# A change to a kernel

A Trainium2 kernel in raw Bass. Each change is traced through the code before it is run; then its result is given, and at the end why.

## The inputs

From the reference program:

~~~python
kernel_name = 'mk_perceiver_d1_seqx_r8_2a6f53'
~~~

The reference program's inputs, by name, type and shape:

~~~text
x: float32 [32, 64, 256]
ctx_2048: float32 [32, 1601, 256]
mask_BxS2_bk0: bool [32, 1601]
L0_attn_in_proj_w: float32 [1344, 256]
L0_attn_conv_w: float32 [768, 1, 4]
L0_attn_conv_b: float32 [768]
L0_attn_dt_bias: float32 [64]
L0_attn_A_log: float32 [64]
L0_attn_D: float32 [64]
L0_attn_norm_w: float32 [512]
L0_attn_out_proj_w: float32 [256, 512]
L0_ffn_gate_weight: float32 [32, 256]
L0_ffn_gate_up_proj: float32 [32, 192, 256]
L0_ffn_down_proj: float32 [32, 256, 96]
~~~

## The kernel

This version passes the check below. Parts that the changes do not touch are left out, as marked.

~~~python
from contextlib import ExitStack
import concourse.bass as bass
from concourse import mybir
F32 = mybir.dt.float32
I32 = mybir.dt.int32
U32 = mybir.dt.uint32
U8 = mybir.dt.uint8
ALU = mybir.AluOpType
ACT = mybir.ActivationFunctionType
AX = mybir.AxisListType
P = 128
D = 256
KD = D // P
B, SEQ, CTX = 32, 64, 1601
TOK = B * SEQ
TILES = TOK // P
TB = P // SEQ
CHUNKS = -(-CTX // P)
LAST = CHUNKS - 1
LAST_ROWS = CTX - LAST * P
INTER, STATE, HEADS, HD, TAPS = 512, 128, 64, 8, 4
CONV = INTER + 2 * STATE
CB = CONV // P
IB = INTER // P
PROJ = INTER + CONV + HEADS
LEVELS = (32, 16, 8, 4, 2, 1)
NL = len(LEVELS)
EXPERTS, TOP, EI, KEEP = 32, 8, 96, 0.8
GE = 4
GROUPS = EXPERTS // GE
GW = GE * EI
HB = GW // P
# ... lines 33 to 39 stand in the diff
        def sem(name):
            return stack.enter_context(nc.semaphore(name))
        fresh = []
        def loop_sem(name):
            fresh.append(sem(name))
            return fresh[-1]
        def start_loop_sems(eng):
            for s in fresh:
                eng.sem_inc(s, 1)
            fresh.clear()
        bank = [stack.enter_context(nc.psum_tensor(f"bank{n}", [P, 512], F32)) for n in range(8)]
        ident = sb("ident", [P, P])
        ones = sb("ones", [P, P])
        level_sum = sb("level_sum", [P, NL, P])
        level_mask = sb("level_mask", [P, NL, P])
        expert_no = sb("expert_no", [P, EXPERTS, TOP])
        minus_half = sb("minus_half", [P, TILES])
        w_in_sb = sb("w_in_sb", [P, KD, PROJ])
        w_out_sb = sb("w_out_sb", [P, IB, D])
        w_router_sb = sb("w_router_sb", [P, KD, EXPERTS])
        conv_w_sb = sb("conv_w_sb", [P, CB, TAPS])
        conv_b_sb = sb("conv_b_sb", [P, CB])
        dt_bias_sb = sb("dt_bias_sb", [P, HEADS])
        neg_a = sb("neg_a", [P, HEADS])
        half_d = sb("half_d", [P, HEADS])
        norm_sb = sb("norm_sb", [P, IB])
        x_all = sb("x_all", [P, TILES, D])
        xt_all = sb("xt_all", [P, TILES, D])
        dt_all = sb("dt_all", [P, TILES, HEADS])
        adt_all = sb("adt_all", [P, TILES, HEADS])
        comb_all = sb("comb_all", [P, TILES, EXPERTS])
        xn = sb("xn", [P, D])
        xt = sb("xt", [P, KD, P])
        stats = sb("stats", [P, 6])
        moments = sb("moments", [P, 2])
        var_eps = sb("var_eps", [P, 1])
        rstd = sb("rstd", [P, 1])
        phase = stack.enter_context(ExitStack())
        def tmp(name, shape, dt=F32):
            return phase.enter_context(nc.sbuf_tensor(name, shape, dt))
        CW = TB * D + TB * (D + 1)
        chunks = tmp("chunks", [P, 2, CHUNKS, CW])
        ctx_t_sb = [[chunks[:, p, c, 0:TB * D].rearrange("p (b k m) -> p b k m", b=TB, k=KD)
                     for c in range(CHUNKS)] for p in range(2)]
        ctx_sb = [[chunks[:, p, c, TB * D:CW].rearrange("p (b d) -> p b d", b=TB)
                   for c in range(CHUNKS)] for p in range(2)]
        mask_u8 = tmp("mask_u8", [P, CHUNKS, B], U8)
# ... lines 87 to 134 stand in the diff
        rows_ready = loop_sem("rows_ready")
# ... lines 136 to 141 stand in the diff
        ln2_stats = loop_sem("ln2_stats")
        ln2_moments = loop_sem("ln2_moments")
        ln2_var = loop_sem("ln2_var")
        ln2_rstd = loop_sem("ln2_rstd")
        ln2_normed = loop_sem("ln2_normed")
        ln2_turned = loop_sem("ln2_turned")
# ... lines 148 to 159 stand in the diff
                start_loop_sems(sp)
# ... lines 161 to 189 stand in the diff
                pool.memset(ones[:], 1.0).then_inc(ones_set, 1)
                pool.memset(minus_half[:], -0.5).then_inc(half_set, 1)
                for p in range(2):
                    for c in range(CHUNKS):
                        last = pool.memset(ctx_sb[p][c][:, :, D:D + 1], 1.0)
                last.then_inc(ones_col, 1)
                pool.wait_ge(half_set, 1)
                pool.wait_ge(ln1_step, 3)
                pool.tensor_tensor(rstd1[:], var1[:], minus_half[:], ALU.pow).then_inc(ln1_rstd, 1)
                with pool.Fori(0, TILES) as t:
                    pool.wait_ge(ln2_var, after(t + 1))
                    pool.tensor_tensor(rstd[:], var_eps[:], minus_half[:, 0:1], ALU.pow).then_inc(ln2_rstd, 1)
                    pool.wait_ge(ln2_ready, after(t + 1))
                    pool.tensor_copy(xt_all[:, t, :], xt[:].rearrange("p k m -> p (k m)")).then_inc(xt_kept, 1)
# ... lines 204 to 218 stand in the diff
                last.then_inc(ln1_step, 1)
                dve.wait_ge(ln1_step, 1)
                for t in range(TILES):
                    last = dve.bn_aggr(moments1[:, t, :], stats1[:, t, :])
                last.then_inc(ln1_step, 1)
# ... lines 224 to 406 stand in the diff
        phase = stack.enter_context(ExitStack())
        step_abs = tmp("step_abs", [P, TILES * HEADS])
        step_exp = tmp("step_exp", [P, TILES * HEADS])
        step_log = tmp("step_log", [P, TILES * HEADS])
        z_abs = sem("z_abs")
        z_exp = sem("z_exp")
        z_log = sem("z_log")
        a_exp = sem("a_exp")
        step_done = sem("step_done")
        gu_loaded = sem("gu_loaded")
        down_loaded = sem("down_loaded")
        dt_flat = dt_all[:].rearrange("p t h -> p (t h)")
        conv = tmp("conv", [P, CB, P])
        conv_tanh = tmp("conv_tanh", [P, CB, P])
        act2 = tmp("act2", [P, CB, P])
        decay = tmp("decay", [P, NL, HEADS])
# ... lines 423 to 425 left out
        own = tmp("own", [P, HEADS])
# ... lines 427 to 434 left out
        y_sum = tmp("y_sum", [P, 1])
# ... lines 436 to 512 left out
        xr_kept = sem("xr_kept")
# ... lines 514 to 516 left out
        with nc.Block() as block:
            @block.sync
            def _(sp):
                start_loop_sems(sp)
        with nc.Block() as block:
            @block.sync
            def _(sp):
                for n, e in enumerate(range(0, EXPERTS, 8)):
                    sp.dma_start(w_gu_sb[:, :, e:e + 8, :],
                                 w_gu.rearrange("(k p) e f -> p k e f", p=P)[:, :, e:e + 8, :]).then_inc(gu_loaded, 16)
                sp.dma_start(w_down_sb[:], w_down.rearrange("(n p) d -> p n d", p=P)).then_inc(down_loaded, 16)
            @block.scalar
            def _(act):
                act.activation(neg_a[:], neg_a[:], ACT.Exp).then_inc(a_exp, 1)
                act.activation(step_abs[:], dt_flat, ACT.Abs).then_inc(z_abs, 1)
                act.wait_ge(z_abs, 1)
# ... lines 533 to 538 stand in the diff
                    act.copy(xs[:].rearrange("p k m -> p (k m)"), xt_all[:, t, :]).then_inc(xs_ready, 1)
                    act.wait_ge(conv_projected, after(t + 1))
                    act.wait_ge(conv_acted, after(t))
                    for m in CONV_ORDER:
                        act.activation(conv[:, m, :], ps_conv_block(m), ACT.Identity, bias=conv_b_sb[:, m:m + 1],
                                       scale=conv_w_sb[:, m, TAPS - 1:TAPS]).then_inc(conv_first, 1)
                    act.wait_ge(decay_summed, after(t + 1))
                    act.activation(decay[:], ps_decay, ACT.Exp).then_inc(decay_ready, 1)
                    act.wait_ge(conv_step, after((t + 1) * (TAPS - 1) * CB))
                    act.activation(conv_tanh[:], conv[:], ACT.Tanh, scale=0.5).then_inc(conv_tanhed, 1)
                    act.wait_ge(gate_projected, after(t + 1))
                    act.activation(gate_tanh[:], ps_gate[:], ACT.Tanh, scale=0.5).then_inc(gate_tanhed, 1)
                    act.wait_ge(y_gated_ready, after(t + 1))
                    act.activation(y_square[:], y_gated[:], ACT.Square, accum_out=y_sum[:]).then_inc(y_summed, 1)
                    act.wait_ge(y_turned, after(t + 1))
                    act.copy(yt[:], ps_yt).then_inc(yt_ready, 1)
                    act.wait_ge(ln3_turned, after(t + 1))
                    act.copy(xr[:], ps_x3).then_inc(xr_ready, 1)
                    act.wait_ge(xr_ready, after(t + 1))
                    waited(act)
                    act.copy(xt_all[:, t, :], xr[:].rearrange("p k m -> p (k m)")).then_inc(xr_kept, 1)
                    act.wait_ge(router_step, after(t * ROUTER_STEPS + 1))
                    act.activation(r_exp[:], ps_logit, ACT.Exp, bias=r_max[:, 0:1], accum_out=r_sum[:]
                                   ).then_inc(r_exped, 1)
            @block.gpsimd
            def _(pool):
                with pool.Fori(0, TILES) as t:
                    pool.wait_ge(decay_ready, after(t + 1))
                    pool.wait_ge(xdt_ready, after(t + 1))
                    for j in range(NL - 1):
                        pool.tensor_tensor(by_head(xdec[:, j, :]), by_head(xdt[:]), spread(decay[:, j, :]),
                                           ALU.mult).then_inc(xdec_ready, 1)
# ... lines 571 to 693 left out
            def _(pe):
                pe.wait_ge(step_done, 6 + IB)
                with pe.Fori(0, TILES) as t:
# ... lines 697 to 699 left out
                    for m in range(CB):
                        for k in range(KD):
                            last = pe.matmul(ps_conv_block(m), w_in_sb[:, k, INTER + m * P:INTER + (m + 1) * P],
# ... lines 703 to 705 left out
                    for k in range(KD):
                        last = pe.matmul(ps_gate[:], xs[:, k, :], w_in_sb[:, k, 0:INTER],
# ... lines 708 to 710 left out
                    for j in range(NL):
                        last = pe.matmul(ps_decay[:, j, :], level_sum[:, j, :], adt_all[:, t, :],
# ... lines 713 to 716 left out
                    for m in range(IB):
                        last = pe.transpose(ps_x[:, m * P:(m + 1) * P], act2[:, m, :], ident[:])
# ... lines 719 to 732 left out
                    for m in range(IB):
                        last = pe.transpose(ps_yt[:, m, :], y_gated[:, m * P:(m + 1) * P], ident[:])
                    last.then_inc(y_turned, 1)
                    pe.wait_ge(yt_ready, after(t + 1))
                    for m in range(IB):
                        last = pe.matmul(ps_mix, yt[:, m, :], w_out_sb[:, m, :], start=(m == 0), stop=(m == IB - 1))
                    last.then_inc(mixed, 1)
                    pe.wait_ge(ln3_normed, after(t + 1))
                    for k in range(KD):
                        last = pe.transpose(ps_x3[:, k, :], xn[:, k * P:(k + 1) * P], ident[:])
                    last.then_inc(ln3_turned, 1)
                    pe.wait_ge(xr_ready, after(t + 1))
                    for k in range(KD):
                        last = pe.matmul(ps_logit, xr[:, k, :], w_router_sb[:, k, :], start=(k == 0), stop=(k == KD - 1))
                    last.then_inc(routed, 1)
# ... lines 748 to 750 left out
        gate = tmp("gate", [P, 2, GW])
# ... lines 752 to 754 left out
        ps_gate_e = [bank[0][:, 0:GW], bank[1][:, 0:GW]]
        ps_up_e = [bank[2][:, 0:GW], bank[3][:, 0:GW]]
        ps_ht = [bank[4][:, 0:GW], bank[5][:, 0:GW]]
        ps_y = bank[6][:, 0:D]
# ... lines 759 to 765 left out
        downed = sem("downed")
        summed = loop_sem("summed")
        added = loop_sem("added")
        stored = sem("stored")
        with nc.Block() as block:
            @block.sync
            def _(sp):
                start_loop_sems(sp)
        with nc.Block() as block:
            @block.sync
            def _(sp):
                out_v = out.rearrange("(t p) d -> t p d", p=P)
                with sp.Fori(0, TILES) as t:
                    sp.wait_ge(added, after(t + 1))
                    sp.dma_start(out_v[t], x_all[:, t, :]).then_inc(stored, 16)
# ... lines 781 to 786 stand in the diff
                    act.copy(xe[:].rearrange("p k m -> p (k m)"), xt_all[:, t, :]).then_inc(xe_ready, 1)
                    for g in range(GROUPS + 1):
                        if g < GROUPS:
                            act.wait_ge(gu_projected, after(t * GROUPS + g + 1))
                            act.activation(gate[:, g % 2, :], ps_gate_e[g % 2], ACT.Silu).then_inc(gate_silued, 1)
                        if g >= 1:
                            act.wait_ge(h_turned, after(t * GROUPS + g))
                            act.copy(ht[:, (g - 1) % 2, :], ps_ht[(g - 1) % 2]).then_inc(ht_ready, 1)
            @block.gpsimd
            def _(pool):
                with pool.Fori(0, TILES) as t:
                    for g in range(GROUPS):
                        pool.wait_ge(up_gated, after(t * GROUPS + g + 1))
                        pool.tensor_tensor(hidden[:, g % 2, :].rearrange("p (e f) -> p e f", e=GE),
                                           up_gate[:, g % 2, :].rearrange("p (e f) -> p e f", e=GE),
                                           comb_all[:, t, g * GE:(g + 1) * GE].unsqueeze(2).broadcast_to([P, GE, EI]),
                                           ALU.mult).then_inc(weighted, 1)
            @block.vector
            def _(dve):
                with dve.Fori(0, TILES) as t:
                    for g in range(GROUPS):
# ... lines 808 to 810 left out
                        dve.tensor_tensor(up_gate[:, g % 2, :], gate[:, g % 2, :], ps_up_e[g % 2], ALU.mult
                                          ).then_inc(up_gated, 1)
                    dve.wait_ge(summed, after(t + 1))
                    dve.tensor_tensor(x_all[:, t, :], ps_y, x_all[:, t, :], ALU.add).then_inc(added, 1)
            @block.tensor
            def _(pe):
                pe.wait_ge(gu_loaded, 64)
                pe.wait_ge(down_loaded, 16)
                with pe.Fori(0, TILES) as t:
                    def project(g):
# ... lines 821 to 824 left out
                        for ps, f in ((ps_gate_e, 0), (ps_up_e, EI)):
                            for k in range(KD):
                                last = pe.matmul(ps[g % 2].rearrange("p (e f) -> p e f", e=GE), xe[:, k, :],
# ... lines 828 to 830 left out
                    def turn(g):
                        pe.wait_ge(weighted, after(t * GROUPS + g + 1))
                        for m in range(HB):
                            last = pe.transpose(ps_ht[g % 2][:, m * P:(m + 1) * P],
                                                hidden[:, g % 2, m * P:(m + 1) * P], ident[:])
                        last.then_inc(h_turned, 1)
                    def down(g):
# ... lines 838 to 840 left out
                        for m in range(HB):
                            last = pe.matmul(ps_y, ht[:, g % 2, m * P:(m + 1) * P], w_down_sb[:, g * HB + m, :],
# ... lines 843 to 851 left out
def after(n):
    return n + 1
# ... lines 854 to 856 left out
def level_constants():
    import numpy as np
    at = np.arange(P)
    total = np.zeros((P, NL, P), np.float32)
    mask = np.zeros((P, NL, P), np.float32)
    for j, half in enumerate(LEVELS):
# ... lines 863 to 867 left out
        after = same & second[None, :] & (k > middle[None, :]) & (k <= tok)
        before = same & ~second[None, :] & (k > tok) & (k <= middle[None, :])
        total[:, j, :] = after | before
        mask[:, j, :] = 0.25 * (same & ~second[:, None] & second[None, :])
    return total, mask
def kernel(x, ctx_2048, mask_BxS2_bk0, L0_attn_in_proj_w, L0_attn_conv_w, L0_attn_conv_b, L0_attn_dt_bias,
           L0_attn_A_log, L0_attn_D, L0_attn_norm_w, L0_attn_out_proj_w, L0_ffn_gate_weight,
           L0_ffn_gate_up_proj, L0_ffn_down_proj):
    import numpy as np
    import concourse.bacc as bacc
    from concourse.bass_utils import run_bass_kernel_spmd
    a = np.asarray
    total, mask = level_constants()
    ctx = a(ctx_2048).reshape(TILES, TB, CTX, D)
    arrays = {
        "x": a(x).reshape(TOK, D),
        "ctx": ctx,
        "ctx_t": ctx.transpose(0, 1, 3, 2),
        "mask_t": a(mask_BxS2_bk0).T,
        "w_in": a(L0_attn_in_proj_w).T,
        "conv_w": a(L0_attn_conv_w).reshape(CONV, TAPS),
        "conv_b": a(L0_attn_conv_b).reshape(CB, P).T,
        "dt_bias": np.broadcast_to(a(L0_attn_dt_bias), (P, HEADS)),
        "a_log": np.broadcast_to(a(L0_attn_A_log), (P, HEADS)),
        "skip_d": np.broadcast_to(a(L0_attn_D), (P, HEADS)),
        "norm_w": a(L0_attn_norm_w).reshape(IB, P).T,
        "w_out": a(L0_attn_out_proj_w).T,
# ... lines 895 to 900 stand in the diff
        "c_expert": np.broadcast_to(np.arange(EXPERTS, dtype=np.float32)[None, :, None], (P, EXPERTS, TOP)),
    }
    arrays = {f"in_{k}": np.ascontiguousarray(v) for k, v in arrays.items()}
    nc = bacc.Bacc("TRN2", target_bir_lowering=False, num_devices=1)
    args = [nc.dram_tensor(k, v.shape, mybir.dt.from_np(v.dtype), kind="ExternalInput").ap()
            for k, v in arrays.items()]
    out = nc.dram_tensor("out_dram", (TOK, D), F32, kind="ExternalOutput").ap()
    build(nc, *args, out)
    r = run_bass_kernel_spmd(nc, [arrays], core_ids=[0])
    return r.results[0]["out_dram"].reshape(B, SEQ, D)
~~~

## The check

Each version is built for the chip and then run in the instruction-level simulator with its race detector on. The run must end, and the outputs must be finite and agree with the reference within bounds. A version can fail by a data race, a semaphore race, a deadlock, NaN or inf, wrong values, a read of memory that it has not written, or a refusal by the build. The simulator fills memory that was never written with NaN and refuses most reads of bytes that still belong to an earlier tile. The race detector takes semaphore waits and drains, with what follows from them, as order. Queue order serves between TensorE's matmuls and transposes, except in the row-tile case below; on another engine it does not order a compute instruction's write after an earlier compute instruction's read, whatever the distance. It also counts as data races, when nothing orders them, two engines on one PSUM bank and 32-partition quadrant, reads included; two matmuls from different row tiles of one tiling mode into one bank and quadrant; and two Pool instructions in which different Q7 cores both read or both write the same 16 partitions, the cores being counted from each operand's start partition. A wait on an engine's compute instruction covers its earlier compute instructions. Most reads of SBUF or PSUM bytes last written under another tensor's name are refused, padding included.

## Change 1, to the kernel above

~~~diff
--- before.py
+++ after.py
@@ -33,7 +33,7 @@
 EPS = 1e-5
 MASKED = 1e30
 def build(nc, x, ctx, ctx_t, mask_t, w_in, conv_w, conv_b, dt_bias, a_log, skip_d, norm_w, w_out,
-          w_router, w_gu, w_down, c_ident, c_sum, c_mask, c_expert, out):
+          w_router, w_gu, w_down, c_before, c_ident, c_sum, c_mask, c_expert, out):
     with ExitStack() as stack:
         def sb(name, shape, dt=F32):
             return stack.enter_context(nc.sbuf_tensor(name, shape, dt))
@@ -87,48 +87,59 @@
         mask_f = tmp("mask_f", [P, CHUNKS * B])
         mask_bias = tmp("mask_bias", [P, CHUNKS, B])
         count = tmp("count", [1, CHUNKS * TILES])
-        flags = tmp("flags", [1, CHUNKS * TILES], I32)
+        before_last = tmp("before_last", [1, CHUNKS, TILES])
+        any_active = tmp("any_active", [1, CHUNKS * TILES])
+        first_f = tmp("first_f", [1, TILES])
+        first_chunk = tmp("first_chunk", [1, TILES], I32)
+        n_active = tmp("n_active", [1, TILES], I32)
         stats1 = tmp("stats1", [P, TILES, 6])
         moments1 = tmp("moments1", [P, TILES, 2])
         var1 = tmp("var1", [P, TILES])
         rstd1 = tmp("rstd1", [P, TILES])
+        qn = tmp("qn", [P, D])
+        qt = tmp("qt", [P, KD, P])
         col_max = tmp("col_max", [P, P])
         q_max = tmp("q_max", [P, 1])
         max_diag = tmp("max_diag", [P, P])
         max_rows = tmp("max_rows", [P, P])
-        probs = tmp("probs", [P, CHUNKS, P])
+        masked = [tmp(f"masked{p}", [P, CHUNKS, P]) for p in range(2)]
         valid = tmp("valid", [P, 1])
         denom = tmp("denom", [P, 1])
         weight = tmp("weight", [P, 1])
+        scrap = tmp("scrap", [P, 2])
         ps_qt = bank[0][:, 0:D].rearrange("p (k m) -> p k m", k=KD)
-        ps_xt = bank[0][:, D:2 * D].rearrange("p (k m) -> p k m", k=KD)
+        ps_fence_s = bank[0][:, 510:512]
         ps_s = [bank[1 + c // 4][:, (c % 4) * P:(c % 4 + 1) * P] for c in range(CHUNKS)]
         ps_o = bank[5]
+        ps_fence_o = bank[5][:, 510:512]
         ps_max = bank[6][:, 0:P]
         ps_rows = bank[6][:, P:2 * P]
-        ps_dt = bank[6][:, 2 * P:2 * P + HEADS]
-        ps_fence = bank[5][:, 510:512]
+        ps_xt = bank[7][:, 0:D].rearrange("p (k m) -> p k m", k=KD)
+        ps_dt = bank[7][:, D:D + HEADS]
         ps_count = bank[7][0:1, 0:CHUNKS * B]
         x_loaded = sem("x_loaded")
         mask_cleared = sem("mask_cleared")
         mask_loaded = sem("mask_loaded")
         const_loaded = sem("const_loaded")
+        weights_loaded = sem("weights_loaded")
         ones_set = sem("ones_set")
         half_set = sem("half_set")
-        mask_ready = sem("mask_ready")
+        mask_step = sem("mask_step")
         counted = sem("counted")
-        flags_ready = sem("flags_ready")
+        first_ready = sem("first_ready")
         ln1_step = sem("ln1_step")
         ln1_rstd = sem("ln1_rstd")
         ones_col = sem("ones_col")
         ctx_loaded = [sem("ctx_loaded0"), sem("ctx_loaded1")]
-        gathered = loop_sem("gathered")
+        wait_taken = sem("wait_taken")
         q_normed = loop_sem("q_normed")
         q_turned = loop_sem("q_turned")
         q_ready = loop_sem("q_ready")
         scored = loop_sem("scored")
         max_cleared = loop_sem("max_cleared")
+        chunk_masked = loop_sem("chunk_masked")
         chunk_maxed = loop_sem("chunk_maxed")
+        maxed = loop_sem("maxed")
         max_turned = loop_sem("max_turned")
         q_maxed = loop_sem("q_maxed")
         diag_ready = loop_sem("diag_ready")
@@ -136,6 +147,7 @@
         rows_copied = loop_sem("rows_copied")
         shifted = loop_sem("shifted")
         exped = loop_sem("exped")
+        gathered = loop_sem("gathered")
         denom_ready = loop_sem("denom_ready")
         weight_ready = loop_sem("weight_ready")
         x2_ready = loop_sem("x2_ready")
@@ -148,12 +160,31 @@
         ln2_ready = loop_sem("ln2_ready")
         xt_kept = loop_sem("xt_kept")
         dt_projected = loop_sem("dt_projected")
-        dt_biased = sem("dt_biased")
-        def active(eng, c, t):
-            return eng.value_load(flags[0:1, bass.ds(t + c * TILES, 1)], min_val=0, max_val=1)
-        wait_taken = sem("wait_taken")
+        dt_biased = loop_sem("dt_biased")
         def waited(eng):
             eng.sem_inc(wait_taken, 1)
+        def first_of(eng, t):
+            return eng.value_load(first_chunk[0:1, bass.ds(t, 1)], min_val=0, max_val=LAST)
+        def active_chunks(eng, first, work):
+            work(LAST)
+            def back(c):
+                if c >= 0:
+                    with eng.If(first <= c):
+                        work(c)
+                        back(c - 1)
+            back(LAST - 1)
+        def rows(c):
+            return P if c < LAST else LAST_ROWS
+        def in_step(eng, step, lead=0):
+            for i in range(-lead, 1):
+                step(i, i % 2)
+            with eng.Fori(0, (TILES - 2) // 2) as j:
+                for n in (1, 2):
+                    step(j * 2 + n, n % 2)
+            for i in (TILES - 1, TILES):
+                step(i, i % 2)
+        def exists(i, ahead):
+            return not isinstance(i, int) or 0 <= i + ahead < TILES
         with nc.Block() as block:
             @block.sync
             def _(sp):
@@ -161,29 +192,28 @@
         with nc.Block() as block:
             @block.sync
             def _(sp):
-                sp.dma_start(x_all[:], x.rearrange("(t p) d -> p t d", p=P)).then_inc(x_loaded, 16)
                 sp.wait_ge(mask_cleared, 1)
                 sp.dma_start(mask_u8[:, 0:LAST, :],
                              mask_t[0:LAST * P, :].rearrange("(c p) b -> p c b", p=P)).then_inc(mask_loaded, 16)
                 sp.dma_start(mask_u8[0:LAST_ROWS, LAST, :], mask_t[LAST * P:CTX, :]).then_inc(mask_loaded, 16)
-                sp.wait_ge(flags_ready, 1)
+                sp.wait_ge(first_ready, 1)
                 sp.wait_ge(ones_col, 1)
-                with sp.Fori(0, TILES // 2) as j:
+                def load_tile(t, p):
+                    def load(c):
+                        n = rows(c)
+                        sp.dma_start(ctx_t_sb[p][c][:, :, :, 0:n],
+                                     ctx_t[t].rearrange("b (k p) m -> p b k m", p=P)[:, :, :, c * P:c * P + n]
+                                     ).then_inc(ctx_loaded[p], 16)
+                        sp.dma_start(ctx_sb[p][c][0:n, :, 0:D],
+                                     ctx[t, :, c * P:c * P + n, :].rearrange("b m d -> m b d")
+                                     ).then_inc(ctx_loaded[p], 16)
+                    active_chunks(sp, first_of(sp, t), load)
+                load_tile(0, 0)
+                load_tile(1, 1)
+                with sp.Fori(1, TILES // 2) as j:
                     for p in range(2):
-                        t = j * 2 + p
-                        def load(c):
-                            n = P if c < LAST else LAST_ROWS
-                            sp.dma_start(ctx_t_sb[p][c][:, :, :, 0:n],
-                                         ctx_t[t].rearrange("b (k p) m -> p b k m", p=P)[:, :, :, c * P:c * P + n]
-                                         ).then_inc(ctx_loaded[p], 16)
-                            sp.dma_start(ctx_sb[p][c][0:n, :, 0:D],
-                                         ctx[t, :, c * P:c * P + n, :].rearrange("b m d -> m b d")
-                                         ).then_inc(ctx_loaded[p], 16)
-                        sp.wait_ge(gathered, after(t))
-                        load(LAST)
-                        for c in range(LAST):
-                            with sp.If(active(sp, c, t) > 0):
-                                load(c)
+                        sp.wait_ge(gathered, after(j * 2 + p - 1))
+                        load_tile(j * 2 + p, p)
             @block.gpsimd
             def _(pool):
                 pool.memset(mask_u8[:], 0).then_inc(mask_cleared, 1)
@@ -204,15 +234,25 @@
             @block.vector
             def _(dve):
                 dve.wait_ge(mask_loaded, 32)
-                dve.tensor_copy(mask_f[:], mask_u8[:].rearrange("p c b -> p (c b)")).then_inc(mask_ready, 1)
-                dve.wait_ge(mask_ready, 1)
+                dve.tensor_copy(mask_f[:], mask_u8[:].rearrange("p c b -> p (c b)")).then_inc(mask_step, 1)
+                dve.wait_ge(mask_step, 1)
                 dve.tensor_scalar(mask_bias[:].rearrange("p c b -> p (c b)"), mask_f[:], MASKED, MASKED,
-                                  ALU.mult, ALU.subtract).then_inc(mask_ready, 1)
+                                  ALU.mult, ALU.subtract).then_inc(mask_step, 1)
                 dve.wait_ge(counted, 1)
                 dve.tensor_reduce(count[:], ps_count.rearrange("p (n b) -> p n b", b=TB), AX.X, ALU.add
-                                  ).then_inc(mask_ready, 1)
-                dve.wait_ge(mask_ready, 3)
-                dve.tensor_scalar(flags[:], count[:], 1.0, None, ALU.min).then_inc(flags_ready, 1)
+                                  ).then_inc(mask_step, 1)
+                dve.wait_ge(mask_step, 3)
+                dve.tensor_scalar(any_active[:], count[:], 1.0, None, ALU.min).then_inc(mask_step, 1)
+                dve.wait_ge(mask_step, 4)
+                dve.wait_ge(const_loaded, 32)
+                dve.tensor_tensor(any_active[:], any_active[:], before_last[:].rearrange("p c t -> p (c t)"), ALU.mult
+                                  ).then_inc(mask_step, 1)
+                dve.wait_ge(mask_step, 5)
+                dve.tensor_reduce(first_f[:], any_active[:].rearrange("p (c t) -> p t c", t=TILES), AX.X, ALU.min
+                                  ).then_inc(mask_step, 1)
+                dve.wait_ge(mask_step, 6)
+                dve.tensor_scalar(n_active[:], first_f[:], -1.0, 1.0, ALU.mult, ALU.add)
+                dve.tensor_scalar(first_chunk[:], first_f[:], float(LAST), None, ALU.add).then_inc(first_ready, 1)
                 dve.wait_ge(x_loaded, 16)
                 for t in range(TILES):
                     last = dve.bn_stats(stats1[:, t, :], x_all[:, t, :])
@@ -224,183 +264,194 @@
                 dve.wait_ge(ln1_step, 2)
                 dve.tensor_scalar(var1[:], moments1[:, :, 1], EPS, None, ALU.add).then_inc(ln1_step, 1)
                 dve.wait_ge(ln1_rstd, 1)
-                dve.wait_ge(const_loaded, 13 * 16)
+                dve.wait_ge(weights_loaded, 11 * 16)
                 n_max = dve.alloc_register("dve_chunks_maxed")
-                n_sub = dve.alloc_register("dve_chunks_shifted")
                 dve.reg_mov(n_max, 0)
-                dve.reg_mov(n_sub, 0)
-                total = TILES * CHUNKS
-                with dve.Fori(0, TILES) as t:
-                    dve.wait_ge(q_turned, after(t))
-                    dve.tensor_scalar(xn[:], x_all[:, t, :], moments1[:, t, 0:1], rstd1[:, bass.ds(t, 1)],
+                def norm_queries(t):
+                    if not (isinstance(t, int) and t == 0):
+                        dve.wait_ge(q_turned, after(t))
+                    dve.tensor_scalar(qn[:], x_all[:, t, :], moments1[:, t, 0:1], rstd1[:, bass.ds(t, 1)],
                                       ALU.subtract, ALU.mult).then_inc(q_normed, 1)
-                    dve.memset(col_max[:], -MASKED).then_inc(max_cleared, 1)
-                    dve.wait_ge(max_cleared, after(t + 1))
-                    def take_max(c):
-                        n = P if c < LAST else LAST_ROWS
-                        v = dve.snap(n_max, min_val=0, max_val=total)
-                        dve.wait_ge(chunk_maxed, after(v))
-                        for b in range(TB):
-                            cols = slice(b * SEQ, (b + 1) * SEQ)
-                            last = dve.scalar_tensor_tensor(
-                                out=col_max[0:n, cols], in0=ps_s[c][0:n, cols],
-                                scalar=mask_bias[0:n, c, bass.ds(t * TB + b, 1)], in1=col_max[0:n, cols],
-                                op0=ALU.add, op1=ALU.max)
-                        last.then_inc(chunk_maxed, 1)
-                        dve.reg_add(n_max, n_max, 1)
-                    dve.wait_ge(scored, after(t + 1))
-                    waited(dve)
-                    take_max(LAST)
-                    for c in range(LAST):
-                        with dve.If(active(dve, c, t) > 0):
-                            take_max(c)
-                    dve.wait_ge(max_turned, after(t + 1))
-                    dve.tensor_reduce(q_max[:], ps_max, AX.X, ALU.max).then_inc(q_maxed, 1)
-                    dve.wait_ge(q_maxed, after(t + 1))
-                    dve.tensor_scalar(max_diag[:], ident[:], q_max[:, 0:1], None, ALU.mult).then_inc(diag_ready, 1)
-                    dve.tensor_scalar(valid[:], q_max[:], -0.5 * MASKED, None, ALU.is_gt)
-                    dve.wait_ge(rows_copied, after(t + 1))
-                    def shift(c):
-                        n = P if c < LAST else LAST_ROWS
-                        for b in range(TB):
-                            cols = slice(b * SEQ, (b + 1) * SEQ)
-                            last = dve.scalar_tensor_tensor(
-                                out=probs[0:n, c, cols], in0=ps_s[c][0:n, cols],
-                                scalar=mask_bias[0:n, c, bass.ds(t * TB + b, 1)], in1=max_rows[0:n, cols],
-                                op0=ALU.add, op1=ALU.subtract)
-                        last.then_inc(shifted, 1)
-                    shift(LAST)
-                    for c in range(LAST):
-                        with dve.If(active(dve, c, t) > 0):
-                            shift(c)
-                    dve.wait_ge(gathered, after(t + 2))
-                    dve.reciprocal(denom[:], ps_o[:, D:D + 1]).then_inc(denom_ready, 1)
-                    dve.wait_ge(denom_ready, after(t + 1))
-                    dve.tensor_tensor(weight[:], denom[:], valid[:], ALU.mult).then_inc(weight_ready, 1)
-                    dve.wait_ge(weight_ready, after(t + 1))
-                    dve.scalar_tensor_tensor(out=x_all[:, t, :], in0=ps_o[:, 0:D], scalar=weight[:, 0:1],
-                                             in1=x_all[:, t, :], op0=ALU.mult, op1=ALU.add).then_inc(x2_ready, 1)
-                    dve.wait_ge(x2_ready, after(t + 1))
-                    waited(dve)
-                    dve.bn_stats(stats[:], x_all[:, t, :]).then_inc(ln2_stats, 1)
-                    dve.wait_ge(ln2_stats, after(t + 1))
-                    waited(dve)
-                    dve.bn_aggr(moments[:], stats[:]).then_inc(ln2_moments, 1)
-                    dve.wait_ge(ln2_moments, after(t + 1))
-                    dve.tensor_scalar(var_eps[:], moments[:, 1:2], EPS, None, ALU.add).then_inc(ln2_var, 1)
-                    dve.wait_ge(ln2_rstd, after(t + 1))
-                    dve.tensor_scalar(xn[:], x_all[:, t, :], moments[:, 0:1], rstd[:, 0:1],
-                                      ALU.subtract, ALU.mult).then_inc(ln2_normed, 1)
-                    dve.wait_ge(dt_projected, after(t + 1))
-                    dve.tensor_tensor(dt_all[:, t, :], ps_dt, dt_bias_sb[:], ALU.add).then_inc(dt_biased, 1)
+                def step(i, p):
+                    first = first_of(dve, i) if exists(i, 0) else None
+                    if exists(i, 0):
+                        def take_max(c):
+                            n = rows(c)
+                            v = dve.snap(n_max, min_val=0, max_val=TILES * CHUNKS)
+                            dve.tensor_tensor(
+                                masked[p][0:n, c, :].rearrange("p (b s) -> p b s", b=TB),
+                                ps_s[c][0:n, :].rearrange("p (b s) -> p b s", b=TB),
+                                mask_bias[0:n, c, bass.ds(i * TB, TB)].unsqueeze(2).broadcast_to([n, TB, SEQ]),
+                                ALU.add).then_inc(chunk_masked, 1)
+                            dve.wait_ge(chunk_masked, after(v + 1))
+                            dve.wait_ge(chunk_maxed, after(v))
+                            dve.tensor_tensor(col_max[0:n, :], col_max[0:n, :], masked[p][0:n, c, :], ALU.max
+                                              ).then_inc(chunk_maxed, 1)
+                            dve.reg_add(n_max, n_max, 1)
+                        if exists(i, -1):
+                            dve.wait_ge(max_turned, after(i))
+                        dve.memset(col_max[:], -MASKED).then_inc(max_cleared, 1)
+                        dve.wait_ge(max_cleared, after(i + 1))
+                        dve.wait_ge(scored, after(i + 1))
+                        waited(dve)
+                        active_chunks(dve, first, take_max)
+                        dve.memset(scrap[:, 0:1], 0.0).then_inc(maxed, 1)
+                    if exists(i, -1):
+                        t = i - 1
+                        dve.wait_ge(gathered, after(t + 1))
+                        dve.reciprocal(denom[:], ps_o[:, D:D + 1]).then_inc(denom_ready, 1)
+                        dve.wait_ge(denom_ready, after(t + 1))
+                        dve.tensor_tensor(weight[:], denom[:], valid[:], ALU.mult).then_inc(weight_ready, 1)
+                    if exists(i, 0):
+                        dve.wait_ge(max_turned, after(i + 1))
+                        dve.tensor_reduce(q_max[:], ps_max, AX.X, ALU.max).then_inc(q_maxed, 1)
+                        dve.wait_ge(q_maxed, after(i + 1))
+                        dve.tensor_scalar(max_diag[:], ident[:], q_max[:, 0:1], None, ALU.mult).then_inc(diag_ready, 1)
+                        dve.tensor_scalar(valid[:], q_max[:], -0.5 * MASKED, None, ALU.is_gt)
+                    if exists(i, -1):
+                        t = i - 1
+                        dve.wait_ge(weight_ready, after(t + 1))
+                        dve.scalar_tensor_tensor(out=x_all[:, t, :], in0=ps_o[:, 0:D], scalar=weight[:, 0:1],
+                                                 in1=x_all[:, t, :], op0=ALU.mult, op1=ALU.add).then_inc(x2_ready, 1)
+                        dve.wait_ge(x2_ready, after(t + 1))
+                        waited(dve)
+                        dve.bn_stats(stats[:], x_all[:, t, :]).then_inc(ln2_stats, 1)
+                        dve.wait_ge(ln2_stats, after(t + 1))
+                        waited(dve)
+                        dve.bn_aggr(moments[:], stats[:]).then_inc(ln2_moments, 1)
+                        dve.wait_ge(ln2_moments, after(t + 1))
+                        dve.tensor_scalar(var_eps[:], moments[:, 1:2], EPS, None, ALU.add).then_inc(ln2_var, 1)
+                    if exists(i, 1):
+                        norm_queries(i + 1)
+                    if exists(i, -1):
+                        dve.wait_ge(ln2_rstd, after(t + 1))
+                        dve.tensor_scalar(xn[:], x_all[:, t, :], moments[:, 0:1], rstd[:, 0:1],
+                                          ALU.subtract, ALU.mult).then_inc(ln2_normed, 1)
+                    if exists(i, 0):
+                        def shift(c):
+                            n = rows(c)
+                            dve.tensor_tensor(masked[p][0:n, c, :], masked[p][0:n, c, :], max_rows[0:n, :],
+                                              ALU.subtract)
+                        dve.wait_ge(rows_copied, after(i + 1))
+                        waited(dve)
+                        active_chunks(dve, first, shift)
+                        dve.memset(scrap[:, 0:1], 0.0).then_inc(shifted, 1)
+                    if exists(i, -1):
+                        dve.wait_ge(dt_projected, after(t + 1))
+                        dve.tensor_tensor(dt_all[:, t, :], ps_dt, dt_bias_sb[:], ALU.add).then_inc(dt_biased, 1)
+                in_step(dve, step, lead=1)
             @block.scalar
             def _(act):
+                act.dma_start(x_all[:], x.rearrange("(t p) d -> p t d", p=P)).then_inc(x_loaded, 16)
+                act.dma_start(before_last[:], c_before).then_inc(const_loaded, 16)
                 act.dma_start(ident[:], c_ident).then_inc(const_loaded, 16)
-                act.dma_start(level_sum[:], c_sum).then_inc(const_loaded, 16)
-                act.dma_start(level_mask[:], c_mask).then_inc(const_loaded, 16)
-                act.dma_start(expert_no[:], c_expert).then_inc(const_loaded, 16)
-                act.dma_start(w_in_sb[:], w_in.rearrange("(k p) n -> p k n", p=P)).then_inc(const_loaded, 16)
-                act.dma_start(w_out_sb[:], w_out.rearrange("(k p) n -> p k n", p=P)).then_inc(const_loaded, 16)
-                act.dma_start(w_router_sb[:], w_router.rearrange("(k p) n -> p k n", p=P)).then_inc(const_loaded, 16)
-                act.dma_start(conv_w_sb[:], conv_w.rearrange("(k p) n -> p k n", p=P)).then_inc(const_loaded, 16)
-                act.dma_start(conv_b_sb[:], conv_b).then_inc(const_loaded, 16)
-                act.dma_start(dt_bias_sb[:], dt_bias).then_inc(const_loaded, 16)
-                act.dma_start(neg_a[:], a_log).then_inc(const_loaded, 16)
-                act.dma_start(half_d[:], skip_d).then_inc(const_loaded, 16)
-                act.dma_start(norm_sb[:], norm_w).then_inc(const_loaded, 16)
-                n_exp = act.alloc_register("act_chunks_exped")
-                act.reg_mov(n_exp, 0)
-                total = TILES * CHUNKS
-                act.wait_ge(flags_ready, 1)
-                with act.Fori(0, TILES) as t:
-                    act.wait_ge(q_turned, after(t + 1))
-                    act.wait_ge(xt_kept, after(t))
-                    act.copy(xt[:], ps_qt).then_inc(q_ready, 1)
-                    act.wait_ge(rows_ready, after(t + 1))
-                    act.copy(max_rows[:], ps_rows).then_inc(rows_copied, 1)
-                    def exponent(c):
-                        n = P if c < LAST else LAST_ROWS
-                        v = act.snap(n_exp, min_val=0, max_val=total)
-                        act.wait_ge(shifted, after(v + 1))
-                        act.activation(probs[0:n, c, :], probs[0:n, c, :], ACT.Exp, scale=D ** -0.5
-                                       ).then_inc(exped, 1)
-                        act.reg_add(n_exp, n_exp, 1)
-                    exponent(LAST)
-                    for c in range(LAST):
-                        with act.If(active(act, c, t) > 0):
-                            exponent(c)
-                    act.wait_ge(ln2_turned, after(t + 1))
-                    act.copy(xt[:], ps_xt).then_inc(ln2_ready, 1)
+                act.dma_start(level_sum[:], c_sum).then_inc(weights_loaded, 16)
+                act.dma_start(level_mask[:], c_mask).then_inc(weights_loaded, 16)
+                act.dma_start(expert_no[:], c_expert).then_inc(weights_loaded, 16)
+                act.dma_start(w_in_sb[:], w_in.rearrange("(k p) n -> p k n", p=P)).then_inc(weights_loaded, 16)
+                act.dma_start(w_out_sb[:], w_out.rearrange("(k p) n -> p k n", p=P)).then_inc(weights_loaded, 16)
+                act.dma_start(w_router_sb[:], w_router.rearrange("(k p) n -> p k n", p=P)).then_inc(weights_loaded, 16)
+                act.dma_start(conv_w_sb[:], conv_w.rearrange("(k p) n -> p k n", p=P)).then_inc(weights_loaded, 16)
+                act.dma_start(conv_b_sb[:], conv_b).then_inc(weights_loaded, 16)
+                act.dma_start(dt_bias_sb[:], dt_bias).then_inc(weights_loaded, 16)
+                act.dma_start(neg_a[:], a_log).then_inc(weights_loaded, 16)
+                act.dma_start(half_d[:], skip_d).then_inc(weights_loaded, 16)
+                act.dma_start(norm_sb[:], norm_w).then_inc(weights_loaded, 16)
+                act.wait_ge(ones_set, 1)
+                act.activation(scrap[:, 1:2], ones[:, 0:1], ACT.Exp)
+                act.wait_ge(first_ready, 1)
+                def step(i, p):
+                    if exists(i, 0):
+                        act.wait_ge(rows_ready, after(i + 1))
+                        act.copy(max_rows[:], ps_rows).then_inc(rows_copied, 1)
+                    if exists(i, 1):
+                        act.wait_ge(q_turned, after(i + 2))
+                        act.copy(qt[:], ps_qt).then_inc(q_ready, 1)
+                    if exists(i, -1):
+                        act.wait_ge(ln2_turned, after(i))
+                        if exists(i, -2):
+                            act.wait_ge(xt_kept, after(i - 1))
+                        act.copy(xt[:], ps_xt).then_inc(ln2_ready, 1)
+                    if exists(i, 0):
+                        def exponent(c):
+                            n = rows(c)
+                            act.activation(masked[p][0:n, c, :], masked[p][0:n, c, :], ACT.Exp, scale=D ** -0.5)
+                        first = first_of(act, i)
+                        act.wait_ge(shifted, after(i + 1))
+                        waited(act)
+                        active_chunks(act, first, exponent)
+                        act.activation(scrap[:, 1:2], ones[:, 0:1], ACT.Exp).then_inc(exped, 1)
+                in_step(act, step, lead=1)
             @block.tensor
             def _(pe):
-                pe.wait_ge(mask_ready, 1)
+                pe.wait_ge(mask_step, 1)
                 pe.wait_ge(ones_set, 1)
                 pe.matmul(ps_count, ones[:, 0:1], mask_f[:], start=True, stop=True).then_inc(counted, 1)
-                pe.matmul(ps_fence, ones[:], ones[:, 0:2], start=True, stop=True).then_inc(gathered, 1)
-                pe.wait_ge(const_loaded, 13 * 16)
-                n_s = pe.alloc_register("pe_chunks_scored")
-                n_pv = pe.alloc_register("pe_chunks_summed")
+                pe.wait_ge(const_loaded, 32)
+                pe.wait_ge(weights_loaded, 11 * 16)
                 n_ld = [pe.alloc_register(f"pe_chunks_loaded{p}") for p in range(2)]
-                for r in (n_s, n_pv, *n_ld):
+                for r in n_ld:
                     pe.reg_mov(r, 0)
-                total = TILES * CHUNKS
-                pe.wait_ge(flags_ready, 1)
-                with pe.Fori(0, TILES // 2) as j:
-                    for p in range(2):
-                        t = j * 2 + p
-                        pe.wait_ge(q_normed, after(t + 1))
-                        for k in range(KD):
-                            last = pe.transpose(ps_qt[:, k, :], xn[:, k * P:(k + 1) * P], ident[:])
-                        last.then_inc(q_turned, 1)
-                        pe.reg_add(n_ld[p], n_ld[p], 1)
-                        for c in range(LAST):
-                            f = active(pe, c, t)
-                            pe.reg_add(n_ld[p], n_ld[p], f)
-                        pe.wait_ge(ctx_loaded[p], pe.snap(n_ld[p], min_val=0, max_val=total) * 32)
-                        pe.wait_ge(q_ready, after(t + 1))
-                        def score(c):
-                            n = P if c < LAST else LAST_ROWS
-                            for b in range(TB):
-                                for k in range(KD):
-                                    pe.matmul(ps_s[c][0:n, b * SEQ:(b + 1) * SEQ],
-                                                     ctx_t_sb[p][c][:, b, k, 0:n],
-                                                     xt[:, k, b * SEQ:(b + 1) * SEQ],
-                                                     start=(k == 0), stop=(k == KD - 1))
-                            pe.reg_add(n_s, n_s, 1)
-                        score(LAST)
-                        for c in range(LAST):
-                            with pe.If(active(pe, c, t) > 0):
-                                score(c)
-                        pe.matmul(ps_fence, ones[:], ones[:, 0:2], start=True, stop=True).then_inc(scored, 1)
-                        pe.wait_ge(chunk_maxed, after(pe.snap(n_s, min_val=0, max_val=total)))
+                pe.wait_ge(first_ready, 1)
+                def turn_queries(t):
+                    pe.wait_ge(q_normed, after(t + 1))
+                    for k in range(KD):
+                        last = pe.transpose(ps_qt[:, k, :], qn[:, k * P:(k + 1) * P], ident[:])
+                    last.then_inc(q_turned, 1)
+                def scores(t, p):
+                    def score(c):
+                        n = rows(c)
+                        for b in range(TB):
+                            for k in range(KD):
+                                pe.matmul(ps_s[c][0:n, b * SEQ:(b + 1) * SEQ], ctx_t_sb[p][c][:, b, k, 0:n],
+                                          qt[:, k, b * SEQ:(b + 1) * SEQ], start=(k == 0), stop=(k == KD - 1))
+                    first = first_of(pe, t)
+                    pe.reg_add(n_ld[p], n_ld[p],
+                               pe.value_load(n_active[0:1, bass.ds(t, 1)], min_val=1, max_val=CHUNKS))
+                    pe.wait_ge(ctx_loaded[p], pe.snap(n_ld[p], min_val=1, max_val=TILES * CHUNKS) * 32)
+                    pe.wait_ge(q_ready, after(t + 1))
+                    active_chunks(pe, first, score)
+                    pe.matmul(ps_fence_s, ones[:], ones[:, 0:2], start=True, stop=True).then_inc(scored, 1)
+                def step(i, p):
+                    t = i - 1
+                    if exists(i, 0):
+                        pe.wait_ge(maxed, after(i + 1))
                         pe.transpose(ps_max, col_max[:], ident[:]).then_inc(max_turned, 1)
-                        pe.wait_ge(diag_ready, after(t + 1))
+                        pe.wait_ge(diag_ready, after(i + 1))
                         pe.matmul(ps_rows, ones[:], max_diag[:], start=True, stop=True).then_inc(rows_ready, 1)
-                        def gather(c):
-                            n = P if c < LAST else LAST_ROWS
-                            v = pe.snap(n_pv, min_val=0, max_val=total)
-                            pe.wait_ge(exped, after(v + 1))
-                            for b in range(TB):
-                                last = pe.matmul(ps_o[b * SEQ:(b + 1) * SEQ, 0:D + 1],
-                                                 probs[0:n, c, b * SEQ:(b + 1) * SEQ],
-                                                 ctx_sb[p][c][0:n, b, :], start=(c == LAST), stop=(c == LAST),
-                                                 skip_group_check=True)
-                            pe.reg_add(n_pv, n_pv, 1)
-                            return last
-                        gather(LAST)
-                        for c in range(LAST):
-                            with pe.If(active(pe, c, t) > 0):
-                                gather(c)
-                        pe.matmul(ps_fence, ones[:], ones[:, 0:2], start=True, stop=True).then_inc(gathered, 1)
+                    if exists(i, 1):
+                        turn_queries(i + 1)
+                    if exists(i, -1):
                         pe.wait_ge(ln2_normed, after(t + 1))
+                        if exists(i, -2):
+                            pe.wait_ge(dt_biased, after(t))
                         for k in range(KD):
                             last = pe.transpose(ps_xt[:, k, :], xn[:, k * P:(k + 1) * P], ident[:])
                         last.then_inc(ln2_turned, 1)
+                    if exists(i, 1):
+                        scores(i + 1, 1 - p)
+                    if exists(i, -1):
                         pe.wait_ge(ln2_ready, after(t + 1))
                         for k in range(KD):
                             last = pe.matmul(ps_dt, xt[:, k, :], w_in_sb[:, k, PROJ - HEADS:PROJ],
                                              start=(k == 0), stop=(k == KD - 1))
                         last.then_inc(dt_projected, 1)
+                    if exists(i, 0):
+                        def gather(c):
+                            n = rows(c)
+                            for b in range(TB):
+                                pe.matmul(ps_o[b * SEQ:(b + 1) * SEQ, 0:D + 1],
+                                          masked[p][0:n, c, b * SEQ:(b + 1) * SEQ],
+                                          ctx_sb[p][c][0:n, b, :], start=(c == LAST), stop=(c == LAST),
+                                          skip_group_check=True)
+                        first = first_of(pe, i)
+                        pe.wait_ge(exped, after(i + 1))
+                        if exists(i, -1):
+                            pe.wait_ge(x2_ready, after(i))
+                        waited(pe)
+                        active_chunks(pe, first, gather)
+                        pe.matmul(ps_fence_o, ones[:], ones[:, 0:2], start=True, stop=True).then_inc(gathered, 1)
+                in_step(pe, step, lead=1)
         phase.close()
         w_gu_sb = sb("w_gu_sb", [P, KD, EXPERTS, 2 * EI])
         w_down_sb = sb("w_down_sb", [P, GROUPS * HB, D])
@@ -533,6 +584,7 @@
                 act.activation(step_exp[:], step_abs[:], ACT.Exp, scale=-1.0).then_inc(z_exp, 1)
                 act.wait_ge(z_exp, 1)
                 act.activation(step_log[:], step_exp[:], ACT.Ln, bias=1.0).then_inc(z_log, 1)
+                act.activation(y_sum[:], ones[:, 0:1], ACT.Exp)
                 with act.Fori(0, TILES) as t:
                     act.wait_ge(gate_projected, after(t))
                     waited(act)
@@ -781,6 +833,7 @@
                 sp.wait_ge(stored, TILES * 16)
             @block.scalar
             def _(act):
+                act.activation(gate[:, 0, 0:1], ones[:, 0:1], ACT.Silu)
                 with act.Fori(0, TILES) as t:
                     act.wait_ge(gu_projected, after(t * GROUPS))
                     waited(act)
@@ -895,6 +948,7 @@
         "w_router": a(L0_ffn_gate_weight).T,
         "w_gu": a(L0_ffn_gate_up_proj).transpose(2, 0, 1),
         "w_down": a(L0_ffn_down_proj).transpose(0, 2, 1).reshape(EXPERTS * EI, D),
+        "c_before": np.broadcast_to(np.arange(-LAST, 1, dtype=np.float32)[None, :, None], (1, CHUNKS, TILES)),
         "c_ident": np.eye(P, dtype=np.float32),
         "c_sum": total,
         "c_mask": mask,
~~~

### Trace

1. Hunks in order.
- `build` gains `c_before`.
- Tiles: `flags` and `probs` go. `before_last`, `any_active`, `first_f`, `first_chunk`, `n_active`, `qn`, `qt`, `masked0/1` and `scrap` arrive.
- Banks: `ps_xt` and `ps_dt` move to bank 7; fences sit at columns 510:512 of banks 0 and 5.
- Semaphores: `weights_loaded`, `mask_step`, `first_ready`, `chunk_masked` and `maxed` are new; `dt_biased` becomes a loop semaphore.
- Helpers `active_chunks`, `in_step` and `exists` appear.
- SP: `x_all` load leaves; two tiles are preloaded.
- Vector: first-chunk arithmetic and a pipelined `step`.
- Scalar: constant DMAs are split over two semaphores; pipelined `step`.
- Tensor: pipelined `step`.
- Later blocks: one early Exp into `y_sum`, one early Silu into `gate`. Host: `c_before`.

2. Flag arithmetic. `c_before` holds c-12 per chunk. With active chunks {5, 9, 12} the products are -7, -3 and 0, so the minimum is -7. `first_chunk` is -7+12=5 and `n_active` is 1+7=8, covering chunks 5..12. With none active, the results are 12 and 1. `n_active` has no increment, but the `first_ready` instruction follows it on the same engine, and a wait covers earlier ones. Steps 1 to 6 of `mask_step` are each waited before use. `before_last` loads through `const_loaded`.

3. `in_step`. With `lead=1`, i=-1 has p=1 and i=0 has p=0. The loop runs j=0..6, giving i=1..14, then 15 and 16 follow. At i=-1, only `exists(i, 1)` holds, so tile 0 is normalised, turned and scored with `1 - p`=0. At i=16 only the `-1` and `-2` parts run. A middle trip i=7 scores tile 8 on p=0, gathers tile 7 on p=1 and finishes tile 6. Indices close.

4. Context loads. Does tile t overwrite parity p before it is used? For t=2, `sp.wait_ge(gathered, after(1))` needs tile 0's gather, which follows its scores. `ctx_loaded[p]` gains 32 per chunk and PE waits 32 times the running `n_active` sum, the whole issued count. The next loads of that parity begin only after the gather, so no other increment can fill it.

5. `masked[p]`: does shift write in place while an earlier maximum reads it? Shift waits `rows_copied`, which follows `rows_ready`, `diag_ready`, `q_maxed`, `max_turned` and `maxed`; the `maxed` memset follows the maxima. Exponent waits `shifted`, gather waits `exped`. Tile i+2 rewrites the parity after `scored` for it, which PE issues after gathering tile i. All are ordered.

6. PSUM. Bank 0: Scalar reads `ps_qt` and PE waits `q_ready` before `ps_fence_s` writes there. Bank 5: gather waits `x2_ready`, after the last Vector read of `ps_o`. Bank 7: `ps_xt` writes wait `dt_biased` for the preceding tile, and `ps_dt` writes wait `ln2_ready`. The early `ps_count` read precedes `first_ready`. Bank 6: next `ps_max` follows `maxed`, later than `q_maxed` and `rows_copied`. Scores of tile i+1 reuse banks 1..4 after `maxed` for tile i.

7. Space: permanent tiles come to about 68 KiB per partition, `chunks` is 2*13*1026*4=106,704 bytes, and the pair of `masked` tiles is 13,312 bytes. With the small tiles the sum stays near 195 KiB, clear of the 208 KiB the Trainium skill gives as usable.

8. Constant DMAs by count. The old code had 13 on `const_loaded`, and every consumer waited `13 * 16`, the full total. Now `const_loaded` carries `before_last` and `ident`: 32, and the waits are 32. That one agrees.

9. `weights_loaded` receives: `level_sum` 1, `level_mask` 2, `expert_no` 3, `w_in_sb` 4, `w_out_sb` 5, `w_router_sb` 6, `conv_w_sb` 7, `conv_b_sb` 8, `dt_bias_sb` 9, `neg_a` 10, `half_d` 11, `norm_sb` 12. That is 12*16=192. The waits are `dve.wait_ge(weights_loaded, 11 * 16)` and `pe.wait_ge(weights_loaded, 11 * 16)`, which is 176. Cross-check: 13 old DMAs less `ident` leaves 12, so the constant is one DMA short.

10. Does queue order on the Scalar engine make 176 mean the first eleven? The Trainium skill's DMA page says completion is not FIFO per issuing engine: each DMA spreads over several engines that finish independently, and a shared semaphore's count can be filled by a later DMA's early completions. So 176 can be met with any one of the twelve, or parts of several, outstanding. All twelve are issued back to back with no wait between them. Thus the wait can be met by different sets of increments, and the remaining increments are not ordered with it.

11. Consequence for data: PE later reads `w_in_sb` in the `ps_dt` matmul, and Vector reads `dt_bias_sb`. Neither has any other printed wait on its load, so those reads are not ordered with the DMA writes either. These reads come well after the wait itself: Vector meets it before `norm_queries(0)`, while `w_in_sb` is first read in step i=1.

12. Remaining places. `y_sum` gets its early write on Scalar; the later `accum_out` follows `y_gated_ready`, reached through Scalar's own later instructions. `gate[:, 0, 0:1]` is rewritten after `gu_projected`, which needs `xe_ready` from a later Scalar copy. `scrap` columns 0 and 1 belong to Vector and Scalar separately, and waits between successive writes cover them.

13. Weighing: the flag logic, pipelining and banks close. The count of 176 against 192 does not close on any schedule, since the ambiguity is in the wait itself. It is met at the wait, ahead of the unordered weight reads that follow from it. The forecast is a semaphore race on `weights_loaded`, with a data race on a weight tile as the next most likely report.

Verdict before the run: it fails with a semaphore race (chance of passing: 5 in 100).

### Result

The version failed with a semaphore race.

~~~text
SemaphoreRace: PE (I-2547) waits for semaphore $104 weights_loaded >= 176, which can be met by Activation (I-2178) (incremented it to 16), Activation (I-2179) (incremented it to 32), Activation (I-2180) (incremented it to 48), Activation (I-2181) (incremented it to 64), Activation (I-2182) (incremented it to 80), Activation (I-2183) (incremented it to 96), Activation (I-2184) (incremented it to 112), Activation (I-2185) (incremented it to 128), Activation (I-2186) (incremented it to 144), Activation (I-2187) (incremented it to 160), Activation (I-2188) (incremented it to 176) and also by Activation (I-2179) (incremented it to 32), Activation (I-2180) (incremented it to 48), Activation (I-2181) (incremented it to 64), Activation (I-2182) (incremented it to 80), Activation (I-2183) (incremented it to 96), Activation (I-2184) (incremented it to 112), Activation (I-2185) (incremented it to 1
~~~

## Trying a fix

Steps 8 to 10 found this fault. PE (I-2547) is `pe.wait_ge(weights_loaded, 11 * 16)`, the 176 of the message. The alternative set begins at Activation (I-2179); the message is cut within it. Vector's equal wait has the same slip. Both need all twelve loads, 192.

~~~diff
--- before.py
+++ after.py
@@ -265,5 +265,5 @@
                 dve.tensor_scalar(var1[:], moments1[:, :, 1], EPS, None, ALU.add).then_inc(ln1_step, 1)
                 dve.wait_ge(ln1_rstd, 1)
-                dve.wait_ge(weights_loaded, 11 * 16)
+                dve.wait_ge(weights_loaded, 12 * 16)
                 n_max = dve.alloc_register("dve_chunks_maxed")
                 dve.reg_mov(n_max, 0)
@@ -389,5 +389,5 @@
                 pe.matmul(ps_count, ones[:, 0:1], mask_f[:], start=True, stop=True).then_inc(counted, 1)
                 pe.wait_ge(const_loaded, 32)
-                pe.wait_ge(weights_loaded, 11 * 16)
+                pe.wait_ge(weights_loaded, 12 * 16)
                 n_ld = [pe.alloc_register(f"pe_chunks_loaded{p}") for p in range(2)]
                 for r in n_ld:
~~~

Twelve DMAs of 16 give exactly 192, so no smaller set of increments meets either wait, and the weight reads behind it are ordered with every load. Nothing waits on PE or Vector before these DMAs are issued, so the larger count adds no deadlock. No space or bank changes. The remaining risk is a fault in the long pipelined rewrite that the early stop hid; a walk through its waits shows none. Chance of passing: 88 in 100.

The patched version passed the check.

The run confirms that 12*16 at both waits clears the semaphore race and leaves no other fault that this check sees; the patched version was not run on a chip. It cures the fault, since each wait now counts every load on `weights_loaded`, and gives up no part of the change. The run tested the two hunks together, so neither is proven alone. The printed code shows no other place to mend.

## Why change 1 failed

The deciding rule comes from the message: a wait that different sets of increments can meet is refused. The replaced code was protected by waiting for the full total, `const_loaded, 13 * 16`.

On a chip the hazard is real too: at 176 the load of `w_in_sb` or `dt_bias_sb` may be incomplete, and no other printed wait covers the reads in step i=1. How often it would strike was not run.

The trace in hindsight. The forecast was right for the right cause. Steps 8 to 10 decided it and hold: the totals there and the point that queue order does not choose which loads have finished. Step 12 rested on left-out lines: "`gu_projected`, which needs `xe_ready`" depends on a wait inside `project` that is not printed, and the Vector lines that raise `y_gated_ready` are not printed either. Step 11's second fault was not reported, and it is gone in the patched version, where each wait covers every load. That version also settles, for this check, the pipelining, bank and space steps, since those lines are unchanged in it.

To carry over. When a change splits DMA loads over semaphores, count the DMAs issued on each one, every trip of a loop included, and compare the sum of their increments with every wait. Where no wait, drain or barrier stands between the loads, a wait short of the total identifies no particular set of DMAs, even when one engine issued them all.
